# A change to a kernel

A Trainium2 kernel in Tile for eight cores. Each change is traced through the code before it is run; then its result is given, and at the end why.

## The inputs

From the reference program:

~~~python
kernel_name = 'mk_cond_resid_d1_seqx_r2_696c7f'
~~~

The reference program's inputs, by name, type and shape, before any split over the cores:

~~~text
x: bfloat16 [4, 1024, 512]
cond_256: bfloat16 [4, 128]
L0_cond_Wq: bfloat16 [512, 512]
L0_cond_Wk: bfloat16 [512, 512]
L0_cond_Wv: bfloat16 [512, 512]
L0_cond_Wo: bfloat16 [512, 512]
L0_cond_g1w: bfloat16 [512, 128]
L0_cond_g1b: bfloat16 [512]
L0_cond_b1w: bfloat16 [512, 128]
L0_cond_b1b: bfloat16 [512]
L0_cond_g2w: bfloat16 [512, 128]
L0_cond_g2b: bfloat16 [512]
L0_cond_b2w: bfloat16 [512, 128]
L0_cond_b2b: bfloat16 [512]
L0_cond_gate_w: bfloat16 [2048, 512]
L0_cond_hid_w: bfloat16 [2048, 512]
L0_cond_out_w: bfloat16 [512, 2048]
~~~

## The kernel

This version passes the check below.

~~~python
from contextlib import ExitStack
import concourse.bass as bass
from concourse import mybir
from concourse.libnrt import (
    PhysicalAddress,
    get_dma_mask_from_physical,
    logical_to_physical_core_id,
)
from concourse.masks import make_identity
from concourse.kernels.custom_comms.operand import DstId, remote_transfer
BF = mybir.dt.bfloat16
F32 = mybir.dt.float32
ALU = mybir.AluOpType
ACTF = mybir.ActivationFunctionType
ET = mybir.EngineType
P = 128
SC = 32.0 ** -0.5
EPS = 1e-6
REC_LO, REC_HI = 1e-18, 1e18
I32 = mybir.dt.int32
SLOTS = (0, 1, 4, 5, 2, 3, 6, 7)
def input_shard_spec():
    eight = ("core_a", "core_b", "hbm")
    return {
        "x": (("core_a", "core_b"), None, None),
        "cond_256": (("core_a", "core_b"), None),
        "L0_cond_Wq": ("hbm", None),
        "L0_cond_Wk": ("hbm", None),
        "L0_cond_Wv": ("hbm", None),
        "L0_cond_gate_w": (eight, None),
        "L0_cond_hid_w": (eight, None),
        "L0_cond_out_w": (None, eight),
    }
def phys(arm, rank):
    base = arm.logical - arm.logical % 8
    return logical_to_physical_core_id(base + rank, arm.node_id_4, trn_type="TRN2")
def route(arm, rank):
    dst = phys(arm, rank)
    return PhysicalAddress.from_phys(dst, node_id=arm.node_id_4), get_dma_mask_from_physical(arm.pa.phys, dst)
def kernel(tc, ins, outs):
    nc = tc.nc
    W = {k[len("L0_cond_"):]: v for k, v in ins.items() if k.startswith("L0_cond_")}
    x, cond = ins["x"], ins["cond_256"]
    orow = outs[0][:, :, :].rearrange("b (h q) d -> (b h) q d", h=2)
    with ExitStack() as stack:
        stack.enter_context(tc.manual_schedule(engines={ET.PE, ET.Activation, ET.DVE, ET.Pool}))
        cp = stack.enter_context(tc.sbuf_pool(name="const", bufs=1))
        wp = stack.enter_context(tc.sbuf_pool(name="work", bufs=2))
        fb = stack.enter_context(tc.sbuf_pool(name="fb", bufs=1))
        early_ctx = tc.sbuf_pool(name="early", bufs=1)
        ep = early_ctx.__enter__()
        pre_ctx = tc.psum_pool(name="pre", bufs=7)
        pp = pre_ctx.__enter__()
        every = cp.tile([P, 8, 3072], BF, name="every")
        PIECES = [(0, 2, 0, 512), (2, 1, 0, 512), (3, 1, 0, 256), (3, 1, 256, 512)]
        gats = {pc: cp.tile([P, 8, pc[1], pc[3] - pc[2]], BF, name=f"gat{i}") for i, pc in enumerate(PIECES)}
        ofull = [cp.tile([P, 2, 2, 256], BF, name=f"ofull{b}") for b in range(2)]
        mine = ep.tile([P, 3072], BF, name="mine")
        xs = ep.tile([P, 8, 512], BF, name="xs")
        gw = cp.tile([P, 4, 4, P], BF, name="gw")
        gb = cp.tile([P, 4, 4], BF, name="gb")
        tcol = cp.tile([P, 1], BF, name="tcol")
        wq = ep.tile([P, 2, 512], BF, name="wq")
        wk = ep.tile([P, 2, 512], BF, name="wk")
        wv = ep.tile([P, 2, 512], BF, name="wv")
        wg = ep.tile([P, 2, 512], BF, name="wg")
        wh = ep.tile([P, 2, 512], BF, name="wh")
        wd = ep.tile([P, 4, 256], BF, name="wd")
        wo = cp.tile([P, 4, 512], BF, name="wo")
        xo = cp.tile([P, 4, 512], BF, name="xo")
        ld = nc.sync.dma_start
        def xload(a):
            ld(out=xs[:, a:a + 2, :], in_=x[0, a * P:(a + 2) * P, :].rearrange("(t p) d -> p t d", p=P))
        def condload(i, n):
            ld(out=gw[:, i], in_=W[n + "w"].rearrange("(p c) t -> p c t", p=P))
            ld(out=gb[:, i], in_=W[n + "b"].rearrange("(p c) -> p c", p=P))
        def wload(t, n):
            ld(out=t[:], in_=W[n].rearrange("(a p) d -> p a d", p=P))
        xload(0)
        xload(4)
        ld(out=tcol[:], in_=cond[0, :].rearrange("(p o) -> p o", o=1))
        condload(0, "g1")
        condload(1, "b1")
        wload(wk, "Wk")
        wload(wq, "Wq")
        xload(2)
        xload(6)
        wload(wv, "Wv")
        wload(wg, "gate_w")
        wload(wh, "hid_w")
        wload(wd, "out_w")
        wload(wo, "Wo")
        condload(2, "g2")
        condload(3, "b2")
        pid = nc.sync.partition_id()
        own0 = nc.sync.snap((pid % 2) * 512)
        ld(out=xo[:], in_=x[0, bass.ds(own0, 512), :].rearrange("(t p) d -> p t d", p=P))
        ident = cp.tile([P, P], BF, name="ident")
        nhalf = cp.tile([P, 8], F32, name="nhalf")
        warm = cp.tile([P, 1], F32, name="warm")
        hot = cp.tile([P, 512], BF, name="hot")
        nc.vector.memset(hot[:], 0.0)
        vv = cp.tile([P, 8, 8, 33], BF, name="vv")
        nc.vector.memset(warm[:], 0.0)
        nc.scalar.activation(warm[:], warm[:], ACTF.Exp)
        nc.gpsimd.memset(nhalf[:], -0.5)
        make_identity(nc, ident[:])
        nc.gpsimd.memset(vv[:, :, :, 32:33], 1.0)
        ms = cp.tile([P, 8], F32, name="ms")
        rs = cp.tile([P, 8], F32, name="rs")
        xr = ep.tile([P, 8, 512], BF, name="xr")
        xnT = ep.tile([P, 4, 1024], BF, name="xnT")
        gbv = cp.tile([P, 4, 4], F32, name="gbv")
        gT = [cp.tile([P, 8, P], BF, name=f"gT{i}") for i in range(2)]
        wqT = ep.tile([P, 4, 256], BF, name="wqT")
        wkT = ep.tile([P, 4, 256], BF, name="wkT")
        wvT = ep.tile([P, 4, 256], BF, name="wvT")
        woT = cp.tile([P, 4, 512], BF, name="woT")
        qT = cp.tile([P, 2, 1024], BF, name="qT")
        kT = cp.tile([P, 2, 1024], BF, name="kT")
        def rms(ssq, rstd, n):
            v = wp.tile([P, 8], F32, name="rmsv")
            nc.vector.tensor_scalar(v[:, :n], ssq, 1.0 / 512, EPS, ALU.mult, ALU.add)
            nc.gpsimd.tensor_tensor(rstd, v[:, :n], nhalf[:, :n], ALU.pow)
        def sumsq(a):
            junk = wp.tile([P, 512], BF, name="junk")
            nc.scalar.activation(junk[:], xs[:, a], ACTF.Square, accum_out=ms[:, a:a + 1])
            junk = wp.tile([P, 512], BF, name="junkv")
            nc.vector.tensor_tensor_reduce(junk[:], xs[:, a + 1], xs[:, a + 1], 1.0, 0.0, ALU.mult, ALU.add, ms[:, a + 1:a + 2])
            rms(ms[:, a:a + 2], rs[:, a:a + 2], 2)
        def rescale(a):
            for t in (a, a + 1):
                nc.vector.tensor_scalar(xr[:, t], xs[:, t], rs[:, t:t + 1], None, ALU.mult)
        def copy(eng, dst, src):
            (nc.vector.tensor_copy if eng == "v" else nc.scalar.copy)(dst, src)
        def wtrans_group(pool, tag, dst, src, na, b0, per, eng, stride=False):
            pt = pool.tile([P, per, na * P], BF, name=tag)
            for b in range(per):
                for a in range(na):
                    s = src[:, a, b0 + b::4] if stride else src[:, a, (b0 + b) * P:(b0 + b + 1) * P]
                    nc.tensor.transpose(pt[:, b, a * P:(a + 1) * P], s, ident[:])
            copy(eng, dst[:, b0:b0 + per, :], pt[:])
        def cond_trans(pool, tag, i0, eng):
            pt = pool.tile([P, 8, P], BF, name=tag)
            for i in range(2):
                for c in range(4):
                    nc.tensor.transpose(pt[:, i * 4 + c], gw[:, i0 + i, c], ident[:])
            copy(eng, gT[i0 // 2][:], pt[:])
        def cond_mm(pool, tag, i0):
            pv = pool.tile([P, 8], F32, name=tag)
            for j in range(8):
                nc.tensor.matmul(pv[:, j:j + 1], gT[i0 // 2][:, j], tcol[:], start=j == 0, stop=True, skip_group_check=True)
            nc.vector.tensor_tensor(gbv[:, i0:i0 + 2].rearrange("p i c -> p (i c)"), pv[:],
                                    gb[:, i0:i0 + 2].rearrange("p i c -> p (i c)"), ALU.add)
        def affine(c, hb, src, eng):
            dst = xnT[:, c, hb * 512:(hb + 1) * 512]
            if eng == "a":
                nc.scalar.activation(dst, src, ACTF.Identity, bias=gbv[:, 1, c:c + 1], scale=gbv[:, 0, c:c + 1])
            else:
                nc.vector.tensor_scalar(dst, src, gbv[:, 0, c:c + 1], gbv[:, 1, c:c + 1], ALU.mult, ALU.add)
        def proj_mm(ps, w, quad, tb_, c):
            nc.tensor.matmul(ps[:], w[:, c, quad * P:(quad + 1) * P], xnT[:, c, tb_ * 512:(tb_ + 1) * 512], start=c == 0, stop=c == 3)
        def run(g):
            for _ in g:
                pass
        hpt = pp.tile([P, 512], F32, name="heat", bufs=1)
        def heat(n):
            for _ in range(n):
                nc.tensor.matmul(hpt[:], hot[:, 0:P], hot[:], start=True, stop=True)
        heat(10)
        sumsq(0)
        sumsq(4)
        rescale(0)
        rescale(4)
        pts = [pp.tile([P, 512], BF, name="pre") for c in range(4)]
        def xt(hs):
            for c in range(4):
                for s in (2 * hs, 2 * hs + 1):
                    nc.tensor.transpose(pts[c][:, s * P:(s + 1) * P], xr[:, SLOTS[s], c::4], ident[:])
        cond_trans(pp, "pre", 0, "a")
        xt(0)
        wtrans_group(pp, "pre", wkT, wk, 2, 0, 4, "a", True)
        xt(1)
        cond_mm(pp, "pre", 0)
        wtrans_group(pp, "pre", wqT, wq, 2, 0, 4, "a", True)
        for c in range(4):
            affine(c, 0, pts[c][:], "v")
        def sq_act(a):
            junk = wp.tile([P, 512], BF, name="junk")
            nc.scalar.activation(junk[:], xs[:, a], ACTF.Square, accum_out=ms[:, a:a + 1])
        def sq_dve(a):
            junk = wp.tile([P, 512], BF, name="junkv")
            nc.vector.tensor_tensor_reduce(junk[:], xs[:, a], xs[:, a], 1.0, 0.0, ALU.mult, ALU.add, ms[:, a:a + 1])
        sq_act(2)
        sq_act(6)
        sq_act(7)
        sq_dve(3)
        rms(ms[:, 2:4], rs[:, 2:4], 2)
        heat(2)
        psk = pp.tile([P, 512], F32, name="pre")
        for c in range(4):
            proj_mm(psk, wkT, 0, 0, c)
            if c < 3:
                heat(1)
        copy("v", kT[:, 0, 0:512], psk[:])
        psq = pp.tile([P, 512], F32, name="pre")
        for c in range(4):
            proj_mm(psq, wqT, 0, 0, c)
        copy("a", qT[:, 0, 0:512], psq[:])
        rms(ms[:, 6:8], rs[:, 6:8], 2)
        rescale(2)
        wtrans_group(pp, "pre", wvT, wv, 2, 0, 4, "v", True)
        rescale(6)
        heat(2)
        for gt in gats.values():
            nc.gpsimd.memzero(gt[:])
        pre_ctx.__exit__(None, None, None)
        pss = stack.enter_context(tc.psum_pool(name="ps_s", bufs=2, reuse_waits="tile"))
        psa = stack.enter_context(tc.psum_pool(name="ps_acc", bufs=2, reuse_waits="tile"))
        psm = stack.enter_context(tc.psum_pool(name="ps_mm", bufs=2, reuse_waits="tile"))
        cc = stack.enter_context(tc.collective(
            replica_groups=[list(range(8))],
            shared_outs=[every[:], ofull[0][:], ofull[1][:]] + [gt[:] for gt in gats.values()], sems=7))
        state = {}
        ob = [cp.tile([P, 4, 256], BF, name=f"ob{b}") for b in range(2)]
        recs = [cp.tile([P, 4, 8], F32, name=f"recs{b}") for b in range(2)]
        cnt = cp.tile([P, 2], BF, name="cnt")
        ones = cp.tile([P, 1], BF, name="ones")
        nc.gpsimd.memset(ones[:], 1.0)
        flag = cp.tile([1, 2], I32, name="flag")
        ms2 = cp.tile([P, 4], F32, name="ms2")
        rs2 = cp.tile([P, 4], F32, name="rs2")
        SEM = 0.2
        now = {"pe": 0.0, "act": 0.0, "dve": 0.0, "pool": 0.0}
        at = {}
        banks = [0.0, 0.0]
        nbank = [0]
        def op(eng, dur, ready=0.0):
            now[eng] = max(now[eng], ready) + dur
            return now[eng] + SEM
        def bank():
            return banks[nbank[0] % 2]
        def take(release):
            banks[nbank[0] % 2] = release
            nbank[0] += 1
        def proj(dst, w, quad, tb_, key):
            yield max(bank(), at["x", tb_]), 0.53
            ps = psm.tile([P, 512], F32, name="mm")
            for c in range(4):
                proj_mm(ps, w, quad, tb_, c)
                if c == 1:
                    op("pe", 0.53, max(bank(), at["x", tb_]))
                    yield now["pe"], 0.53
            nc.vector.tensor_copy(dst[:, quad, tb_ * 512:(tb_ + 1) * 512], ps[:])
            at[key, quad, tb_] = op("dve", 0.6, op("pe", 0.53))
            take(at[key, quad, tb_])
        def vproj(s):
            yield max(bank(), at["x", s // 4]), 0.53
            ps = psm.tile([P, 2, 256], F32, name="mm")
            for i in range(2):
                for c in range(4):
                    nc.tensor.matmul(ps[:, i], xnT[:, c, (s + i) * P:(s + i + 1) * P], wvT[:, c, :], start=c == 0, stop=c == 3)
                if i == 0:
                    op("pe", 0.53, max(bank(), at["x", s // 4]))
                    yield now["pe"], 0.53
            nc.vector.tensor_copy(vv[:, s:s + 2, :, 0:32], ps[:].rearrange("p s (h d) -> p s h d", h=8))
            at["v", s] = at["v", s + 1] = op("dve", 0.6, op("pe", 0.53))
            take(at["v", s])
        def wtrans(dst, src, na, b0, per, stride):
            yield bank(), 0.56
            wtrans_group(psm, "mm", dst, src, na, b0, per, "v", stride)
            take(op("dve", 0.6, op("pe", 0.56, bank())))
        def filler_a():
            for hc in range(2):
                yield max(bank(), at["xr"]), 0.56
                pt = psm.tile([P, 2, 512], BF, name="mm")
                for c in (2 * hc, 2 * hc + 1):
                    for s in range(4):
                        nc.tensor.transpose(pt[:, c % 2, s * P:(s + 1) * P], xr[:, SLOTS[4 + s], c::4], ident[:])
                e = op("pe", 0.56, max(bank(), at["xr"]))
                for c in (2 * hc, 2 * hc + 1):
                    affine(c, 1, pt[:, c % 2], "v")
                    at["x", 1] = op("dve", 0.45, e)
                take(at["x", 1])
            yield from vproj(0)
            yield from proj(kT, wkT, 0, 1, "k")
            yield from vproj(2)
            yield from vproj(4)
            yield from vproj(6)
            yield from proj(kT, wkT, 1, 0, "k")
            yield from proj(qT, wqT, 1, 0, "q")
            at["easy"] = 0.0
            yield from proj(kT, wkT, 1, 1, "k")
            mv = mine[:].rearrange("p (w k h) -> p w k h", w=3, k=4)
            yield from wtrans(mv[:, 0], wg, 2, 0, 4, True)
            yield from wtrans(mv[:, 1], wh, 2, 0, 4, True)
            yield from wtrans(mine[:, 2048:3072].rearrange("p (k h) -> p k h", k=2), wd, 4, 0, 2, False)
            state["inc"] = cc.remote_dma_broadcast_einops(every[:], mine[:], remote_sem=cc.sems[0], repeat="R p f -> S p R f")
            at["every"] = now["dve"] + 22.0
            for quad in range(2):
                yield from proj(qT, wqT, quad, 1, "q")
            at["early"] = 0.0
            at["late"] = 0.0
            for b0 in (0, 2):
                yield from wtrans(woT, wo, 4, b0, 2, False)
            yield bank(), 0.56
            cond_trans(psm, "mm", 2, "v")
            e = op("dve", 0.6, op("pe", 0.56, bank()))
            take(e)
            yield max(bank(), e), 0.1
            cond_mm(psm, "mm", 2)
            take(op("dve", 0.1, op("pe", 0.1, max(bank(), e))))
        class Source:
            def __init__(self):
                self.q = []
                self.head = None
            def add(self, g):
                self.q.append(g)
            def peek(self):
                while self.head is None and self.q:
                    self.head = next(self.q[0], None)
                    if self.head is None:
                        self.q.pop(0)
                return self.head
            def emit(self):
                self.peek()
                self.head = next(self.q[0], None)
                if self.head is None:
                    self.q.pop(0)
        fill, urgent, hcs = Source(), Source(), Source()
        pre = [Source(), Source()]
        outb = [Source(), Source()]
        units = [(b, 2 * q + i, m) for b in range(2) for q in range(2) for m in range(8) for i in range(2)]
        Sx, accs = {}, {}
        def emit_qk(u):
            b, p, m = u
            quad = p // 2
            S = pss.tile([P, 2, 512], F32, name="S")
            for i in range(2):
                h = 2 * p + i
                r = slice(32 * (h % 4), 32 * (h % 4) + 32)
                nc.tensor.matmul(S[:, i], kT[r, quad, m * P:(m + 1) * P], qT[r, quad, b * 512:(b + 1) * 512], start=True, stop=True)
            e = op("pe", 0.3, max(at["q", quad, b], at["k", quad, m // 4], at.get(("S", p % 2), 0.0)))
            pT = wp.tile([P, 2, 512], BF, name="pT", bufs=8)
            nc.scalar.activation(pT[:], S[:], ACTF.Exp, scale=SC)
            Sx[u] = pT
            at["S", p % 2] = at["exp", u] = op("act", 0.904, e)
        def emit_pv(u):
            b, p, m = u
            if m == 0:
                accs[p] = psa.tile([P, 512], F32, name="acc")[:, 0:264].rearrange("p (k d) -> p k d", k=8)
            acc, pT = accs[p], Sx.pop(u)
            for i in range(2):
                for t in range(4):
                    k = i * 4 + t
                    nc.tensor.matmul(acc[:, k], pT[:, i, t * P:(t + 1) * P], vv[:, m, 2 * p + i], start=(m == 0 and k == 0), stop=m == 7, skip_group_check=True)
            e = op("pe", 0.25, max(at["exp", u], at["v", m], at.get(("acc", p % 2), 0.0) if m == 0 else 0.0))
            if m == 7:
                rec = recs[b][:, p]
                nc.vector.reciprocal(rec, acc[:, :, 32])
                op("dve", 0.2, e)
                if p == 3:
                    guard_count(b)
                    at["cnt", b] = op("dve", 0.3)
                dst = ob[b][:, :, p * 64:(p + 1) * 64].rearrange("p t (i d) -> p i t d", i=2)
                nc.vector.tensor_tensor(
                    dst, acc[:, :, 0:32].rearrange("p (i t) d -> p i t d", i=2),
                    rec.rearrange("p (i t) -> p i t", i=2).unsqueeze(3).to_broadcast([P, 2, 4, 32]), ALU.mult)
                at["acc", p % 2] = op("dve", 0.45)
        qF = qT[:].rearrange("p a l -> p (a l)")
        kF = kT[:].rearrange("p a l -> p (a l)")
        vF = vv[:].rearrange("p m h d -> p (m h d)")
        oF = [o[:].rearrange("p t d -> p (t d)") for o in ob]
        GENG = mybir.ALL_ENGINES
        def guard_count(b):
            t = wp.tile([P, 32], F32, name="gt")
            r = recs[b][:].rearrange("p a k -> p (a k)")
            nc.vector.tensor_scalar(t[:], r, REC_LO, None, ALU.is_ge)
            nc.vector.scalar_tensor_tensor(t[:], r, REC_HI, t[:], ALU.is_le, ALU.mult, accum_out=cnt[:, b:b + 1])
        def guard_flag(b):
            ps = psm.tile([1, 1], F32, name="mm")
            nc.tensor.matmul(ps[:], cnt[:, b:b + 1], ones[:], start=True, stop=True)
            nc.vector.tensor_copy(flag[:, b:b + 1], ps[:])
        def guard(b):
            v = nc.values_load(flag[:, b:b + 1], engines=GENG, min_val=0, max_val=4096)
            with tc.If(v < 4096, preferred_fallthrough_block=False):
                with tc.For_i(0, 2) as quad:
                    with tc.For_i(0, 4) as t:
                        for j in range(4):
                            r = slice(32 * j, 32 * j + 32)
                            kz = fb.tile([P, 1024], BF, name="kz")
                            nc.vector.memset(kz[:], 0.0)
                            nc.vector.tensor_copy(kz[r, :], kF[r, bass.ds(quad * 1024, 1024)])
                            mx = fb.tile([P, 8], F32, name="fmx")
                            pT = fb.tile([P, 2, 512], BF, name="fp")
                            S = [psm.tile([P, 512], F32, name="mm") for _ in range(2)]
                            for i in range(2):
                                nc.tensor.matmul(S[i][:], qF[:, bass.ds(quad * 1024 + t * P + b * 512, P)],
                                                 kz[:, i * 512:(i + 1) * 512], start=True, stop=True)
                                nc.vector.reduce_max(mx[:, i:i + 1], S[i][:], axis=mybir.AxisListType.X)
                            nc.vector.tensor_tensor(mx[:, 2:3], mx[:, 0:1], mx[:, 1:2], ALU.max)
                            nc.vector.tensor_scalar(mx[:, 3:4], mx[:, 2:3], -SC, None, ALU.mult)
                            for i in range(2):
                                nc.scalar.activation(pT[:, i], S[i][:], ACTF.Exp, bias=mx[:, 3:4], scale=SC, accum_out=mx[:, 4 + i:5 + i])
                            nc.vector.tensor_tensor(mx[:, 6:7], mx[:, 4:5], mx[:, 5:6], ALU.add)
                            nc.vector.reciprocal(mx[:, 7:8], mx[:, 6:7])
                            pt = psm.tile([P, 8, P], BF, name="mm")
                            for m in range(8):
                                nc.tensor.transpose(pt[:, m], pT[:, m // 4, (m % 4) * P:(m % 4 + 1) * P], ident[:])
                            pn = fb.tile([P, 2, 512], BF, name="fn")
                            nc.vector.tensor_copy(pn[:].rearrange("p i q -> p (i q)"), pt[:].rearrange("p m q -> p (m q)"))
                            po = psm.tile([P, 32], F32, name="mm")
                            for m in range(8):
                                nc.tensor.matmul(po[:], pn[:, m // 4, (m % 4) * P:(m % 4 + 1) * P],
                                                 vF[:, bass.ds(quad * 132 + m * 264 + j * 33, 32)], start=m == 0, stop=m == 7)
                            nc.vector.tensor_scalar(oF[b][:, bass.ds(t * 256 + quad * P + j * 32, 32)], po[:], mx[:, 7:8], None, ALU.mult)
        def exchange(b):
            for arm in tc.SwitchCoreId([ET.Pool], n=256):
                s = arm.logical % 2
                tr = []
                for d in range(2):
                    pa, mask = route(arm, arm.logical % 8 - s + d)
                    tr.append(remote_transfer(
                        dst_ids=[DstId(rid=pa.rid, pnc=pa.pnc)], dma_engine_mask=mask & (0xFF00 if d else 0xFF),
                        remote_sem=cc.sems[1 + b].sem, src=ob[b][:, 2 * d:2 * d + 2, :], dst=ofull[b][:, s]))
                cc.remote_dma_fused(tr)
        late = {}
        def guarded(b):
            at["flag"] = 0.0
            yield max(bank(), at["cnt", b] + (0.0 if b else 0.8)), 0.1
            del at["flag"]
            guard_flag(b)
            e = op("dve", 0.1, op("pe", 0.1, max(bank(), at["cnt", b])))
            take(e)
            yield e, 1.5
            guard(b)
            for eng in ("pe", "act", "dve"):
                op(eng, 1.2, e)
            exchange(b)
            at["o", b] = now["pe"] + 3.0
            if b:
                pre[0].add(chain(1, (0,)))
            else:
                fill.add(chain(0, (0, 1)))
        def out_T(b):
            cc.wait_inc(cc.sems[1 + b], 16, acquire=[ofull[b][:]])
            yield max(bank(), at["o", b]), 0.56
            oT = late["oT", b] = late["lp"].tile([P, 4, 256], BF, name="oT")
            pt = psm.tile([P, 4, 256], BF, name="mm")
            for t in range(2):
                for c in range(4):
                    nc.tensor.transpose(pt[:, c, t * P:(t + 1) * P], ofull[b][:, c // 2, t, (c % 2) * P:(c % 2 + 1) * P], ident[:])
            e = op("pe", 0.56, max(bank(), at["o", b]))
            if b:
                nc.vector.tensor_copy(oT[:, :, 0:P], pt[:, :, 0:P])
                nc.scalar.copy(oT[:, :, P:256], pt[:, :, P:256])
                e = max(op("dve", 0.35, e), op("act", 0.45, e))
            else:
                nc.vector.tensor_copy(oT[:], pt[:])
                e = op("dve", 0.6, e)
            take(e)
            at["oT", b] = e
            late["x2T", b] = late["lp"].tile([P, 4, 256], BF, name="x2T")
            late["xr2", b] = late["lp"].tile([P, 2, 512], BF, name="xr2")
            late["h", b] = late["lp"].tile([P, 4096], BF, name="h")
        def chain(b, ts):
            lp, x1, xx = late["lp"], late["x1"], late["xx"]
            if ts[0] == 0:
                yield from out_T(b)
            oT, x2T, xr2 = late["oT", b], late["x2T", b], late["xr2", b]
            if b and ts == (0,):
                pre[1].add(chain(1, (1,)))
            for t in ts:
                g = 2 * b + t
                yield max(bank(), at["oT", b]), 1.28 if b else 1.07
                ps = psm.tile([P, 512], F32, name="mm")
                if b:
                    nc.tensor.matmul(ps[:], ident[:], xo[:, g], start=True, stop=False)
                for c in range(4):
                    nc.tensor.matmul(ps[:], oT[:, c, t * P:(t + 1) * P], woT[:, c, :], start=not b and c == 0, stop=c == 3)
                e = op("pe", 1.28 if b else 1.07, max(bank(), at["oT", b]))
                junk = lp.tile([P, 512], BF, name="junk2")
                if b:
                    nc.scalar.activation(junk[:], ps[:], ACTF.Square, accum_out=ms2[:, g:g + 1])
                    nc.vector.tensor_copy(x1[:, g], ps[:])
                    d = op("act", 0.75, e)
                    take(max(d, op("dve", 0.65, e)))
                else:
                    nc.vector.tensor_tensor(x1[:, g], ps[:], xo[:, g], ALU.add)
                    take(op("dve", 0.65, e))
                    nc.vector.tensor_tensor_reduce(junk[:], x1[:, g], x1[:, g], 1.0, 0.0, ALU.mult, ALU.add, ms2[:, g:g + 1])
                    d = op("dve", 0.6)
            g0, n = 2 * b + ts[0], len(ts)
            rms(ms2[:, g0:g0 + n], rs2[:, g0:g0 + n], n)
            d = op("pool", 0.67, op("dve", 0.1, d))
            for t in ts:
                g = 2 * b + t
                nc.vector.tensor_scalar(xr2[:, t], x1[:, g], rs2[:, g:g + 1], None, ALU.mult)
                e = op("dve", 0.4, d)
            if ts[-1] == 1:
                for t in range(2):
                    g = 2 * b + t
                    nc.gpsimd.tensor_tensor(xx[:, g], x1[:, g], xo[:, g], ALU.add)
            yield max(bank(), e), 0.28 * n
            pt = psm.tile([P, 4, n * P], BF, name="mm")
            for c in range(4):
                for t in ts:
                    nc.tensor.transpose(pt[:, c, (t - ts[0]) * P:(t - ts[0] + 1) * P], xr2[:, t, c::4], ident[:])
            e = op("pe", 0.28 * n, max(bank(), e))
            for c in range(4):
                dst = x2T[:, c, ts[0] * P:(ts[-1] + 1) * P]
                if b and c % 2:
                    nc.scalar.activation(dst, pt[:, c], ACTF.Identity, bias=gbv[:, 3, c:c + 1], scale=gbv[:, 2, c:c + 1])
                    d = op("act", 0.3, e)
                else:
                    nc.vector.tensor_scalar(dst, pt[:, c], gbv[:, 2, c:c + 1], gbv[:, 3, c:c + 1], ALU.mult, ALU.add)
                    d = op("dve", 0.16 + 0.08 * n, e)
            take(d)
            if b:
                at["x2", 1, ts[0]] = d
                hcs.add(hidden_b(ts[0]))
                return
            at["x2"] = d
            cc.wait_inc(cc.sems[0], state["inc"], acquire=[every[:]])
            yield from mlp_a()
        def swiglu(dst, gate, hid, n):
            lp = late["lp"]
            th = lp.tile([P, n], BF, name="th", bufs=3)
            nc.scalar.activation(th[:], gate, ACTF.Tanh, scale=0.5)
            t1 = lp.tile([P, n], F32, name="t1", bufs=3)
            nc.vector.scalar_tensor_tensor(t1[:], th[:], 1.0, gate, ALU.add, ALU.mult)
            nc.vector.scalar_tensor_tensor(dst, t1[:], 0.5, hid, ALU.mult, ALU.mult)
        def mlp_a():
            xx = late["xx"]
            lp, x2T = late["lp"], late["x2T", 0]
            h = late["h", 0]
            h0 = 0
            while h0 < 16:
                ready = max(at["x2"], at["every"], (0.0 if "attn" in at else bank()))
                if h0 >= HOLD and "attn" not in at:
                    at["held"] = 0.0
                yield ready, 1.07 * (2 if "attn" in at and h0 % 2 == 0 else 1)
                at.pop("held", None)
                wide = "attn" in at
                n = 2 if wide and h0 % 2 == 0 and not urgent.peek() else 1
                gh = (pss if wide else psm).tile([P, 2, n * 256], F32, name="S" if wide else "mm")
                for wi in range(2):
                    for q in range(n):
                        r, o = (h0 + q) // 2, ((h0 + q) % 2) * P
                        for k in range(4):
                            f = wi * 1024 + k * 256 + o
                            nc.tensor.matmul(gh[:, wi, q * 256:(q + 1) * 256], every[:, r, f:f + P], x2T[:, k], start=k == 0, stop=k == 3)
                e = op("pe", 1.07 * n, ready)
                if "attn" in at and "flag" in at:
                    urgent.emit()
                swiglu(h[:, h0 * 256:(h0 + n) * 256], gh[:, 0], gh[:, 1], n * 256)
                e = op("dve", 0.47 * n + 0.2, op("act", 0.27 * n, e))
                if not wide:
                    take(e)
                h0 += n
            hr = e
            res = gats[0, 2, 0, 512][:, 0]
            for t in range(2):
                ps = None
                for hq in range(0, 16, 4):
                    if "attn" not in at:
                        at["held"] = 0.0
                    rb = max(hr, abank())
                    yield rb, 1.07
                    at.pop("held", None)
                    if ps is None:
                        ps = psa.tile([P, 512], F32, name="acc")
                    for hc in range(hq, hq + 4):
                        r, o = hc // 2, 2048 + (hc % 2) * 512
                        nc.tensor.matmul(ps[:], h[:, hc * 256 + t * P:hc * 256 + (t + 1) * P], every[:, r, o:o + 512], start=hc == 0, stop=hc == 15)
                    e = op("pe", 1.07, rb)
                nc.vector.tensor_tensor(res[:, t], ps[:], xx[:, t], ALU.add)
                atake(op("dve", 0.6, e))
            send(0, 2, 0, 512, res, cc.sems[3])
        accb, naccb = [0.0, 0.0], [0]
        def abank():
            return accb[naccb[0] % 2]
        def atake(release):
            accb[naccb[0] % 2] = release
            naccb[0] += 1
        def hidden_b(t):
            lp, x2T = late["lp"], late["x2T", 1]
            hb = late["h", 1]
            groups = [(0, 4), (4, 4), (8, 4)] + ([(12, 2), (14, 2)] if t else [(12, 4)])
            for h0, n in groups:
                yield max(at["x2", 1, t], at["every"]), 0.53 * n
                gh = pss.tile([P, 2, 512], F32, name="S")
                for wi in range(2):
                    for q in range(n):
                        r, o = (h0 + q) // 2, ((h0 + q) % 2) * P
                        for k in range(4):
                            f = wi * 1024 + k * 256 + o
                            nc.tensor.matmul(gh[:, wi, q * P:(q + 1) * P], every[:, r, f:f + P], x2T[:, k, t * P:(t + 1) * P], start=k == 0, stop=k == 3)
                e = op("pe", 0.53 * n, max(at["x2", 1, t], at["every"]))
                a0 = t * 2048 + h0 * P
                swiglu(hb[:, a0:a0 + n * P], gh[:, 0, 0:n * P], gh[:, 1, 0:n * P], n * P)
                at["h", t, h0 // 4] = op("dve", 0.3 * n + 0.3, op("act", 0.14 * n, e))
            outb[t].add(out_b(t))
        def out_b(t):
            lp = late["lp"]
            hb, xx = late["h", 1], late["xx"]
            A, B = (0, 256), (256, 512)
            plan = [(A, 0), (A, 1), (A, 2), (B, 0), (A, 3), (B, 1), (B, 2), (B, 3)] if t else [((0, 512), q) for q in range(4)]
            acc = {}
            for (c0, c1), hq in plan:
                rb = max(at["h", t, hq], abank() if c0 not in acc else 0.0)
                dur = 0.0021 * (c1 - c0)
                yield rb, dur
                if c0 not in acc:
                    acc[c0] = psa.tile([P, 512], F32, name="acc")
                ps = acc[c0]
                for hc in range(4 * hq, 4 * hq + 4):
                    r, o = hc // 2, 2048 + (hc % 2) * 512
                    nc.tensor.matmul(ps[:, c0:c1], hb[:, t * 2048 + hc * P:t * 2048 + (hc + 1) * P], every[:, r, o + c0:o + c1], start=hc == 0, stop=hc == 15)
                e = op("pe", dur, rb)
                if hq == 3:
                    g = 2 + t
                    res = gats[g, 1, c0, c1][:, 0]
                    nc.vector.tensor_tensor(res[:, 0], ps[:, c0:c1], xx[:, g, c0:c1], ALU.add)
                    atake(op("dve", 0.6, e))
                    sem = cc.sems[4 + t + (c0 > 0)]
                    send(g, 1, c0, c1, res, sem)
                    recv(g, 1, c0, c1, sem)
        stores = []
        def store(dst, src):
            st = nc.sync.dma_start(out=dst, in_=src)
            for other in stores:
                tc.declare_no_dep(st.ins, other.ins, reason="output stores are disjoint")
            stores.append(st)
        def send(g, n, c0, c1, src, sem):
            for arm in tc.SwitchCoreId([ET.Pool], n=256):
                rank = arm.logical % 8
                if rank:
                    pa, mask = route(arm, 0)
                    cc.remote_dma(gats[g, n, c0, c1][:, rank], src, remote_sem=sem, pid=pa.pnc, routing_id=pa.rid, dma_engine_mask=mask)
        def recv(g, n, c0, c1, sem):
            for arm in tc.SwitchCoreId([ET.Pool], n=256):
                if arm.logical % 8 == 0:
                    tot = sum(bin(get_dma_mask_from_physical(phys(arm, r), arm.pa.phys)).count("1") for r in range(1, 8))
                    cc.wait_inc(sem, tot, acquire=[gats[g, n, c0, c1][:]])
            with tc.If(pid == 0):
                for t in range(n):
                    store(orow[:, (g + t) * P:(g + t + 1) * P, c0:c1].rearrange("r p d -> p r d"), gats[g, n, c0, c1][:, :, t])
        for quad, hb in ((0, 0),):
            at["k", quad, hb] = at["q", quad, hb] = 0.0
        at["x", 0] = 0.0
        at["xr"] = 0.7
        fill.add(filler_a())
        nq = npv = 0
        HOLD = 14
        EPSL, SLACK = 0.05, 0.6
        while npv < len(units):
            cand = []
            if urgent.peek():
                cand.append((urgent.peek()[0], 0, urgent.emit))
            starved = False
            if nq < len(units):
                b, p, m = units[nq]
                kq, kk = ("q", p // 2, b), ("k", p // 2, m // 4)
                if kq not in at or kk not in at:
                    starved = True
                elif nq - npv < 6:
                    cand.append((max(at[kq], at[kk], at.get(("S", p % 2), 0.0)), 1, "qk"))
            if npv < nq:
                u = units[npv]
                if ("v", u[2]) not in at:
                    starved = True
                else:
                    cand.append((max(at["exp", u], at["v", u[2]], at.get(("acc", u[1] % 2), 0.0) if u[2] == 0 else 0.0), 2, "pv"))
            qk_ready = [c[0] for c in cand if c[1] == 1]
            if fill.peek() and "held" not in at:
                r, dur = fill.peek()
                free = starved or not qk_ready or ("mlp0" in at) or max(now["pe"], r) + dur <= qk_ready[0] + SLACK
                if free:
                    cand.append((r, 0.5 if starved else 3, fill.emit))
            ready = [c for c in cand if c[0] <= now["pe"] + EPSL]
            pick = min(ready, key=lambda c: c[1]) if ready else min(cand, key=lambda c: c[0])
            if pick[2] == "qk":
                u = units[nq]
                if u == (1, 0, 0):
                    while "early" not in at:
                        fill.emit()
                    early_ctx.__exit__(None, None, None)
                    late["lp"] = lp = stack.enter_context(tc.sbuf_pool(name="late", bufs=2, reuse_waits="tile"))
                    late["x1"] = lp.tile([P, 4, 512], F32, name="x1", bufs=1)
                    late["xx"] = lp.tile([P, 4, 512], F32, name="xx", bufs=1)
                emit_qk(u)
                nq += 1
            elif pick[2] == "pv":
                u = units[npv]
                emit_pv(u)
                npv += 1
                if u[1:] == (3, 7):
                    urgent.add(guarded(u[0]))
                    if u[0] == 0:
                        at["mlp0"] = 0.0
            else:
                pick[2]()
        at["attn"] = 0.0
        late_recv = False
        sources = [urgent, pre[0], pre[1], fill, outb[0], hcs, outb[1]]
        while any(x.peek() for x in sources):
            cand = [(x.peek()[0], i, x) for i, x in enumerate(sources) if x.peek()]
            ready = [c for c in cand if c[0] <= now["pe"] + EPSL]
            pick = min(ready, key=lambda c: c[1]) if ready else min(cand, key=lambda c: c[0])
            pick[2].emit()
            if not late_recv and not fill.peek() and ("x2", 1, 1) in at:
                recv(0, 2, 0, 512, cc.sems[3])
                late_recv = True
~~~

## The check

Each version is built for the chip and then run in the instruction-level simulator with its race detector on. The run must end, and the outputs must be finite and agree with the reference within bounds. A version can fail by a data race, a semaphore race, a deadlock, NaN or inf, wrong values, a read of memory that it has not written, or a refusal by the build. The simulator fills memory that was never written with NaN and refuses most reads of bytes that still belong to an earlier tile. Tile gives a tile its slot at its first write; tiles of one tag take their slots in the order in which the code first writes them, while other ready work may be reordered; a deadlock over slots is found when the kernel is built. The race detector takes semaphore waits and drains, with what follows from them, as order. Queue order serves between TensorE's matmuls and transposes, except in the row-tile case below; on another engine it does not order a compute instruction's write after an earlier compute instruction's read, whatever the distance. It also counts as data races, when nothing orders them, two engines on one PSUM bank and 32-partition quadrant, reads included; two matmuls from different row tiles of one tiling mode into one bank and quadrant; and two Pool instructions in which different Q7 cores both read or both write the same 16 partitions, the cores being counted from each operand's start partition. A wait on an engine's compute instruction covers its earlier compute instructions. Most reads of SBUF or PSUM bytes last written under another tensor's name are refused, padding included.

## Change 1, to the kernel above

~~~diff
--- before.py
+++ after.py
@@ -250,7 +250,9 @@
                 proj_mm(ps, w, quad, tb_, c)
                 if c == 1:
                     op("pe", 0.53, max(bank(), at["x", tb_]))
+                    at["open"] = 0.0
                     yield now["pe"], 0.53
+                    del at["open"]
             nc.vector.tensor_copy(dst[:, quad, tb_ * 512:(tb_ + 1) * 512], ps[:])
             at[key, quad, tb_] = op("dve", 0.6, op("pe", 0.53))
             take(at[key, quad, tb_])
@@ -262,7 +264,9 @@
                     nc.tensor.matmul(ps[:, i], xnT[:, c, (s + i) * P:(s + i + 1) * P], wvT[:, c, :], start=c == 0, stop=c == 3)
                 if i == 0:
                     op("pe", 0.53, max(bank(), at["x", s // 4]))
+                    at["open"] = 0.0
                     yield now["pe"], 0.53
+                    del at["open"]
             nc.vector.tensor_copy(vv[:, s:s + 2, :, 0:32], ps[:].rearrange("p s (h d) -> p s h d", h=8))
             at["v", s] = at["v", s + 1] = op("dve", 0.6, op("pe", 0.53))
             take(at["v", s])
@@ -297,10 +301,10 @@
             yield from wtrans(mine[:, 2048:3072].rearrange("p (k h) -> p k h", k=2), wd, 4, 0, 2, False)
             state["inc"] = cc.remote_dma_broadcast_einops(every[:], mine[:], remote_sem=cc.sems[0], repeat="R p f -> S p R f")
             at["every"] = now["dve"] + 22.0
-            for quad in range(2):
-                yield from proj(qT, wqT, quad, 1, "q")
+            yield from proj(qT, wqT, 0, 1, "q")
+            at["late"] = 0.0
+            yield from proj(qT, wqT, 1, 1, "q")
             at["early"] = 0.0
-            at["late"] = 0.0
             for b0 in (0, 2):
                 yield from wtrans(woT, wo, 4, b0, 2, False)
             yield bank(), 0.56
@@ -433,15 +437,21 @@
             e = op("dve", 0.1, op("pe", 0.1, max(bank(), at["cnt", b])))
             take(e)
             yield e, 1.5
+            while "open" in at:
+                fill.emit()
             guard(b)
             for eng in ("pe", "act", "dve"):
                 op(eng, 1.2, e)
             exchange(b)
             at["o", b] = now["pe"] + 3.0
-            if b:
-                pre[0].add(chain(1, (0,)))
-            else:
-                fill.add(chain(0, (0, 1)))
+            if not b:
+                while "early" not in at:
+                    fill.emit()
+                early_ctx.__exit__(None, None, None)
+                late["lp"] = lp = stack.enter_context(tc.sbuf_pool(name="late", bufs=2, reuse_waits="tile"))
+                late["x1"] = lp.tile([P, 4, 512], F32, name="x1", bufs=1)
+                late["xx"] = lp.tile([P, 4, 512], F32, name="xx", bufs=1)
+            pre[0].add(chain(b, (0,) if b else (0, 1)))
         def out_T(b):
             cc.wait_inc(cc.sems[1 + b], 16, acquire=[ofull[b][:]])
             yield max(bank(), at["o", b]), 0.56
@@ -522,7 +532,7 @@
                 return
             at["x2"] = d
             cc.wait_inc(cc.sems[0], state["inc"], acquire=[every[:]])
-            yield from mlp_a()
+            fill.add(mlp_a())
         def swiglu(dst, gate, hid, n):
             lp = late["lp"]
             th = lp.tile([P, n], BF, name="th", bufs=3)
@@ -654,10 +664,12 @@
         nq = npv = 0
         HOLD = 14
         EPSL, SLACK = 0.05, 0.6
+        RATE_A, RATE_B, credit = 0.4, 0.6, 0.0
         while npv < len(units):
             cand = []
-            if urgent.peek():
-                cand.append((urgent.peek()[0], 0, urgent.emit))
+            for x in (urgent, pre[0]):
+                if x.peek():
+                    cand.append((x.peek()[0], 0, x.emit))
             starved = False
             if nq < len(units):
                 b, p, m = units[nq]
@@ -675,26 +687,24 @@
             qk_ready = [c[0] for c in cand if c[1] == 1]
             if fill.peek() and "held" not in at:
                 r, dur = fill.peek()
-                free = starved or not qk_ready or ("mlp0" in at) or max(now["pe"], r) + dur <= qk_ready[0] + SLACK
+                late_by = max(now["pe"], r) + dur - min(qk_ready, default=1e9)
+                free = starved or late_by <= 0 or (credit > 0 and late_by <= SLACK and not ("late" in at and "x2" not in at))
                 if free:
-                    cand.append((r, 0.5 if starved else 3, fill.emit))
+                    cand.append((r, 0.5 if starved else 3 if late_by <= 0 else 0.7, "fill"))
             ready = [c for c in cand if c[0] <= now["pe"] + EPSL]
             pick = min(ready, key=lambda c: c[1]) if ready else min(cand, key=lambda c: c[0])
-            if pick[2] == "qk":
+            if pick[2] == "fill":
+                credit -= fill.peek()[1]
+                fill.emit()
+            elif pick[2] == "qk":
                 u = units[nq]
-                if u == (1, 0, 0):
-                    while "early" not in at:
-                        fill.emit()
-                    early_ctx.__exit__(None, None, None)
-                    late["lp"] = lp = stack.enter_context(tc.sbuf_pool(name="late", bufs=2, reuse_waits="tile"))
-                    late["x1"] = lp.tile([P, 4, 512], F32, name="x1", bufs=1)
-                    late["xx"] = lp.tile([P, 4, 512], F32, name="xx", bufs=1)
                 emit_qk(u)
                 nq += 1
             elif pick[2] == "pv":
                 u = units[npv]
                 emit_pv(u)
                 npv += 1
+                credit += RATE_B if "x2" in at else RATE_A
                 if u[1:] == (3, 7):
                     urgent.add(guarded(u[0]))
                     if u[0] == 0:
~~~

### Trace

1. Hunks in order.
- `proj` and `vproj` set `at["open"]` around their mid-tile yield (tag "mm" of `psm`, 2 slots).
- `filler_a`: the q quads are unrolled, and `at["late"]` is set after quad 0 instead of after quad 1.
- `guarded`: fill is drained while "open". For b=0 the early pool is closed and the late pool opened here. The chain goes to `pre[0]` for both b.
- `chain(0)` ends with `fill.add(mlp_a())`.
- Main loop: `pre[0]` is polled at priority 0, the fill rule uses `credit`, and the pool swap at unit (1,0,0) is removed.

2. "open" and the slots of "mm". Can `guard`'s `S` list, which needs both slots, meet a half-written projection tile? `proj` writes c=0,1, sets "open" and yields. If `guarded` then runs, `guard_flag` takes the other slot and its DVE copy frees it. Next comes `while "open" in at: fill.emit()`; the resumed `proj` deletes the key, writes c=2,3 and copies out. Both slots are released by instructions issued before the `tc.If`. The loop cannot spin, since "open" means fill has a suspended generator. `guarded` lives in `urgent`, so resuming fill from it is not re-entrant. No deadlock comes from this place.

3. `mlp_a` calling `urgent.emit()` from inside fill: it runs only with "flag" set, so it resumes `guarded` from its first yield to `yield e, 1.5`. The `fill.emit()` calls lie after that yield. No generator re-enters itself.

4. Early pool closed in `guarded(0)`. Does anything still read `xs`, `xr`, `xnT`, `wqT`, `mine`? `while "early" not in at: fill.emit()` runs `filler_a` past q quad 1. What remains uses the SBUF tiles `wo`, `woT`, `gw`, `gT`, `gb`, `tcol`, `ident` and `gbv`, all from `cp`. `late["x1"]` and `late["xx"]` exist before `chain(0)` starts, because the `pre[0].add` line follows them. `state["inc"]` is set earlier still, before the q projections. `mine` is the source of a broadcast that may be in flight, but the pools were swapped after that broadcast in the former code too, and the late tiles' reuse is tracked through it by the tile release. The swap itself holds.

5. `late_recv`: `not fill.peek()` and `("x2",1,1)`. `pre[0]` is a FIFO, so `chain(1,(0,))` starts only after `chain(0)` has executed `fill.add(mlp_a())`. The `recv(0,...)` therefore still follows the `send` at the end of `mlp_a`. Semaphore 1's wait comes after `exchange(0)` in emission, so each core sends before it waits.

6. Who writes what `chain(0)` reads? It reads `oT` (from `out_T`), `xo` (loaded), `woT[:, c, :]` for c=0..3, and `gbv[:, 2, ...]`, `gbv[:, 3, ...]`. `woT` is written only by `for b0 in (0, 2): yield from wtrans(woT, wo, 4, b0, 2, False)`. `gbv[:, 2:4]` is written only by the last `cond_mm(psm, "mm", 2)`. All four steps come after `at["early"] = 0.0`. Formerly `chain(0)` was queued in `fill` behind `filler_a`, so the FIFO forced those four steps first. Now `chain(0)` is in `pre[0]`, with priority 0, and the only forced point is "early". Question: does the scheduler happen to finish the four steps in time?

7. Where fill stands at `guarded(0)`. The steps up to "late" cost 1.12 + 4×1.06 (v) + 1.06 + 1.06 + 1.06 + 1.06 (k, k, q, k) + 3×0.56 + 1.06 = about 12.3. Credit grows 0.4 per pv, 12.8 over the 32 units of b=0, and starved picks are charged too. So "late" comes about when unit (1,0,0) needs `("q",0,1)`. From then on `not ("late" in at and "x2" not in at)` shuts the credit route. "x2" is set only at the end of `chain(0)`, so until that chain is over fill may run only when starved or when `late_by <= 0`.

8. Starved after "late": all `k` and `v` exist, and `("q",1,1)` exists once "early" does. No starvation can pull the four steps. That leaves `late_by <= 0`. In steady state a unit costs PE 0.3 + 0.25 = 0.55 and ACT 0.904, so the idle gap before the next qk is about 0.35. A `woT` or `cond_trans` step declares 0.56, giving late_by about +0.2: refused. `nq - npv` stays near 2 or 3, so the `< 6` limit does not empty `qk_ready`.

9. The transient round `guarded(0)`, with T the PE clock after its 1.2 charge; `at["o", 0]` is T+3.0. If q quad 1 is still pending, the drain adds 1.06 to PE: two qk follow to about T+1.7, two pv to about T+2.2, and the next qk is ready near T+2.7. late_by is about +0.06: refused or marginal. If quad 1 had already gone, PE is free near T+1.1 with the next qk near T+2.1; one step of 0.56 fits, a second does not. Neither case fits three 0.56 steps before the chain's first matmul.

10. The chain then. At T+3.0 `out_T` is ready with priority 0. Its DVE copy puts `at["oT", 0]` near T+4.8, and the next yield is again picked ahead of fill. The code emits `nc.tensor.matmul(ps[:], oT[:, c, ...], woT[:, c, :], ...)` with `woT[:, 2:4]`, and likely all of `woT`, not yet written. Tile derives dependencies from emission order, so the later copy into `woT` becomes a write after this read and cannot repair it. Even if both `woT` steps slipped in, `gbv[:, 2:4]` needs two further steps before `x2T` is formed.

11. How it shows. `woT` and `gbv[:, 2:4]` lie in `cp` tiles with no earlier owner, so the bytes were never written; they hold the fill pattern. The direct name is a read of unwritten memory. The clock estimates in steps 7 to 9 are approximate, and a luckier schedule would pass.

12. Weighing: slots, pool swap and receive order hold. The lost ordering of `woT` and `gbv` before `chain(0)` is met first, and the credit rule actively starves their writers. The forecast is a failure by reading memory that was never written, with NaN as the neighbouring reading.

Verdict before the run: it reads memory that it has not written, or goes out of bounds (chance of passing: 20 in 100).

### Result

The version read memory that it had not written, or went out of bounds.

~~~text
concourse.bass_interp.WorkerFailure: Worker process crashed during simulation: 3 (exit code 1), 4 (exit code 1)
Worker 3 raised RuntimeError: Attempt to read data for sbuf tensor woT_178 (id: 41) accessed memory that's uninitialized
(The other workers' errors are in this exception's `raised`, and on stderr.)
~~~

## Trying a fix

Steps 6 to 10 found this fault: worker 3's uninitialized `woT_178` is the `woT` that `chain(0, ...)` multiplies by. A repair must finish `filler_a`, both `woT` steps and both steps behind `gbv[:, 2:4]`, before that chain is queued. The drain in `guarded(0)` stops at "early" and can run on.

~~~diff
--- before.py
+++ after.py
@@ -446,5 +446,5 @@
             at["o", b] = now["pe"] + 3.0
             if not b:
-                while "early" not in at:
+                while fill.peek():
                     fill.emit()
                 early_ctx.__exit__(None, None, None)
~~~

At `guarded(0)` fill holds only `filler_a`, since `mlp_a` is added by the chain queued afterwards. The loop therefore ends, with both halves of `woT`, `gT[1]` and `gbv[:, 2:4]` written before `pre[0]` gets the chain. Each "mm" tile written in the drain is copied out before the next one is written, so two slots suffice. The remaining risk is a fault in the moved pool swap or in the chain's interleaving with attention that the crash hid. Chance of passing: 86 in 100.

The patched version passed the check.

The pass confirms that draining `filler_a` before `chain(0, (0, 1))` is queued removes the crash. It does not show whether `gbv` alone would have failed, and the patched version was not run on a chip. The patch cures the fault. The try's "must" asked for more than the rule does: each writer has to be emitted before the chain step that reads its tensor, not before the chain is queued. The patch gives up the chance to place the four steps between `out_T` and later chain work; drains before the `woT` matmuls and before the `gbv` affines would keep it.

## Why change 1 failed

The message's rule is that a tensor must be written before it is read, and Tile takes that order from emission: a copy emitted after the matmul merely waits for the read.

In the first kernel `fill.add(chain(0, (0, 1)))` put the chain behind `filler_a` in one FIFO, so the writes of `woT` and `gbv[:, 2:4]` were emitted first. On a chip (not run) the matmul would take whatever bytes lay there, so its results would be wrong too.

The trace in hindsight. The forecast was right. Step 6 decided it: "the only forced point is "early""; steps 7 and 8 show why fill does not catch up. Recounted: 12.34 of PE time before "late", 32 × 0.4 = 12.8 credit, and 0.56 − 0.354, about +0.2. Step 10's T+4.8 is an estimate; the code's earliest is 3.0 + 0.56 + 0.2 + 0.6 + 0.2 = T+4.56. Step 4 partly leans on the former code and an unseen tile release for `mine`. The result settles step 9's doubt for `woT`: not both writes came in time. The failing run stopped before showing anything for `gbv`; the patched version forces its writers in the same drain, so its pass does not test them alone. That pass also agrees with the trace's reading of slots, pool swap and receive order.

To carry over. When work moves from a FIFO behind its producers to a queue of higher priority, list every tensor it reads and check that each writer is still emitted before that read; a flag set before the last writer does not ensure it.
